# A change to a kernel

A Trainium2 kernel in raw Bass. Each change is traced through the code before it is run; then its result is given, and at the end why.

## The inputs

From the reference program:

~~~python
kernel_name = 'mk_sandwich_d2_jaxref_r4_b7c72c'
~~~

The reference program's inputs, by name, type and shape:

~~~text
L0_attn_x: float32 [8, 512, 512]
L0_ffn_factors: float32 [8, 512, 512]
L0_ffn_bias: float32 [512]
L1_attn_norm_scale: float32 [512]
L1_attn_split_scale: float32 [512]
L1_attn_Wq: float32 [512, 512]
L1_attn_Wk: float32 [128, 512]
L1_attn_Wv: float32 [128, 512]
L1_attn_Wo: float32 [512, 512]
L1_ffn_gate_w: float32 [1408, 512]
L1_ffn_up_w: float32 [1408, 512]
L1_ffn_down_w: float32 [512, 1408]
L1_ffn_gate_s: float32 [1408]
L1_ffn_up_s: float32 [1408]
L1_ffn_down_s: float32 [512]
~~~

## The kernel

This version passes the check below. Parts that the changes do not touch are left out, as marked.

~~~python
from contextlib import ExitStack
import concourse.bass as bass
from concourse import mybir
P = 128
B = 8
N = 512
T = N // P
HEADS = 8
GROUPS = 2
DH = 64
HPG = HEADS // GROUPS
INTER = 1408
# ... lines 13 to 23 left out
def tile_of(t, i):
    if isinstance(i, int):
        return t[:, i, :]
    return t[:, bass.ds(i, 1), :].rearrange("p a n -> p (a n)")
def rows_of(dram, b):
    if isinstance(b, int):
        return dram[b, :, :].rearrange("(t p) n -> p t n", p=P)
    return dram[bass.ds(b, 1), :, :].rearrange("a (t p) n -> p (a t) n", p=P)
def blocks_of(row):
    return row.rearrange("p (t c) -> p t c", t=T)
def products(nc, out, pairs):
    for n, (lhsT, rhs) in enumerate(pairs):
        last = nc.tensor.matmul(out, lhsT, rhs, start=(n == 0), stop=(n == len(pairs) - 1))
    return last
def wait_alone(eng, s, sem, value):
    eng.wait_ge(sem, value)
    if not isinstance(value, int):
# ... lines 41 to 67 left out
class FirstNorm:
    def __init__(self, nc, s, stack, name):
        def sb(what, shape):
            return stack.enter_context(nc.sbuf_tensor(f"{name}_{what}", shape, F32, side="right"))
        def sem(what):
            return s.stack.enter_context(nc.semaphore(f"{name}_{what}"))
# ... lines 74 to 89 left out
def attention_and_map(nc, s, resident, x_in, xt_in, factors, bias, x_out, attention_buffers, following):
    if True:
        def sb(name, shape, dt=F32):
            return resident.enter_context(nc.sbuf_tensor(name, shape, dt))
        def sem(name):
            return s.stack.enter_context(nc.semaphore("a0_" + name))
# ... lines 96 to 98 left out
        prob = sb("prob", [P, T, N])
# ... lines 100 to 128 left out
        ptl = [sb(f"ptl{p}", [P, T, N], F32R) for p in range(2)]
# ... lines 130 to 132 left out
        m_xn = [x_scaled, prob]
        m_xth, m_xtl = [xh[1], xth0], [xl[1], xtl0]
        mixed = xt
        score = [s.banks.enter_context(nc.psum_tensor(f"score{i}", [P, N], F32)) for i in range(2)]
        turned = [s.banks.enter_context(nc.psum_tensor(f"turned{i}", [P, N], F32)) for i in range(2)]
        context = [s.banks.enter_context(nc.psum_tensor(f"context{i}", [P, N], F32)) for i in range(T)]
        s.score, s.turned, s.output, s.side = score, turned, context[:2], context[2:]
# ... lines 140 to 151 left out
        turn_ready, hi_ready, lo_ready = sem("turn_ready"), sem("hi_ready"), sem("lo_ready")
# ... lines 153 to 156 left out
        m_turned, mix = score, [turned[0], turned[1], context[0], context[1]]
        def map_sem(name):
            return s.stack.enter_context(nc.semaphore("f0_" + name))
# ... lines 160 to 162 left out
        m_xn_ready, m_turn_ready, m_hi_ready, m_lo_ready = (
            map_sem("xn_ready"), map_sem("turn_ready"), map_sem("hi_ready"), map_sem("lo_ready"))
        mix_ready, mixed_ready, m_own_obn, m_ostats, m_opool, m_oscales = (
            map_sem("mix_ready"), map_sem("mixed_ready"), map_sem("own_obn"), map_sem("ostats"), map_sem("opool"),
# ... lines 167 to 170 left out
        s.first_map.mix_ready, s.first_map.mixed_ready, s.first_map.lo_ready = mix_ready, mixed_ready, m_lo_ready
        s.first_map.turn_ready, s.first_map.weights = m_turn_ready, weights
        s.first_map.ctx_normed, s.first_map.added = ctx_normed, m_added
        g, rest = s.g, s.first_map
# ... lines 175 to 178 left out
        def _(sp):
# ... lines 180 to 217 left out
            rest.store_last = store_last
        @block.gpsimd
        def _(pool):
# ... lines 221 to 231 left out
            def scaled_x(b, tiles):
                if b == 0:
                    pool.wait_ge(*((first_scaled, 1) if tiles[0] == 0 else (scales, 1)))
                elif tiles[0] == 0:
# ... lines 236 to 241 left out
            def probabilities(b, p, t):
                pool.wait_ge(inv_ready, b * T + t + 1)
                nc.gpsimd.tensor_scalar(prob[:, t, :], prob[:, t, :], inv_sum[:, p * T + t:p * T + t + 1],
# ... lines 245 to 282 left out
            def body(b, p, first, last):
# ... lines 284 to 297 left out
                elif not first:
# ... lines 299 to 304 left out
                elif not last:
# ... lines 306 to 309 left out
                elif not last:
# ... lines 311 to 342 left out
            rest.pool_body, rest.pool_end, rest.add = map_body, map_end, map_add
        @block.scalar
        def _(act):
# ... lines 346 to 354 left out
            def copy_upper(b, t):
                act.wait_ge(scored, b * T + t + 1)
                nc.scalar.copy(upper[t][:, :], score[t % 2][:, (t + 1) * P:]).then_inc(copied, 1)
            def exp(b, p, t):
# ... lines 359 to 361 left out
                nc.scalar.activation(prob[:, t, :], score[t % 2][:, :], ACT.Exp,
# ... lines 363 to 370 left out
            def hi_of_prob(b, p, g):
                act.wait_ge(turn_ready, b * T + g + 1)
                nc.scalar.copy(pth[p][:, :, block_at(g)], blocks_of(turned[g % 2][:, :])).then_inc(hi_ready, 1)
            def norm(b, t):
# ... lines 375 to 377 left out
                elif b * T + t >= 4:
# ... lines 379 to 391 left out
            def map_hi(b, p, t):
# ... lines 393 to 397 left out
                nc.scalar.copy(m_xth[p][:, :, block_at(t)], blocks_of(m_turned[t % 2][:, :])).then_inc(m_hi_ready, 1)
# ... lines 399 to 409 left out
            def body(b, p, first, last):
# ... lines 411 to 431 left out
                elif first:
# ... lines 433 to 438 left out
                elif first:
# ... lines 440 to 445 left out
                elif first:
# ... lines 447 to 453 left out
                elif not first:
# ... lines 455 to 475 left out
            def query_weights_hi(k):
# ... lines 477 to 479 left out
                nc.scalar.activation(g.wqh[:, k, :], s.prob[:, k, :], ACT.Identity,
# ... lines 481 to 500 left out
            rest.norm = map_norm
        @block.vector
        def _(dve):
            def tile_stats(b, t):
                if b == 0:
                    dve.wait_ge(first_x_loaded[t], 16)
                elif t == 0:
# ... lines 508 to 533 left out
            def maximum(b, p, t):
# ... lines 535 to 537 left out
                nc.vector.reduce_max(neg_max[:, p * T + t:p * T + t + 1], score[t % 2][:, :], AX,
# ... lines 539 to 543 left out
            def lo_of_prob(b, p, g):
                dve.wait_ge(hi_ready, b * T + g + 1)
                nc.vector.tensor_tensor(ptl[p][:, :, block_at(g)], blocks_of(turned[g % 2][:, :]),
                                        pth[p][:, :, block_at(g)].bitcast(F32), ALU.subtract).then_inc(lo_ready, 1)
# ... lines 548 to 576 left out
            def map_lo(b, p, t):
                dve.wait_ge(m_hi_ready, b * T + t + 1)
                nc.vector.tensor_tensor(m_xtl[p][:, :, block_at(t)], blocks_of(m_turned[t % 2][:, :]),
                                        m_xth[p][:, :, block_at(t)].bitcast(F32), ALU.subtract).then_inc(m_lo_ready, 1)
            def mixed_of(b, t):
# ... lines 582 to 586 left out
                nc.vector.scalar_tensor_tensor(out=mixed[:, t, :], in0=mix[t][:, :], scalar=RANK ** -0.5,
                                               in1=bias_rows[:, :], op0=ALU.mult, op1=ALU.add).then_inc(mixed_ready, 1)
            def map_tile_output_stats(b, t):
                dve.wait_ge(mixed_ready, b * T + t + 1)
# ... lines 591 to 606 left out
            def body(b, p, first, last):
# ... lines 608 to 627 left out
                elif not first:
# ... lines 629 to 658 left out
                elif first:
# ... lines 660 to 697 left out
            def query_weights_lo(k):
# ... lines 699 to 701 left out
                nc.vector.scalar_tensor_tensor(out=g.wql[:, k, :], in0=s.prob[:, k, :], scalar=s.feature[:, 3, k:k + 1],
# ... lines 703 to 749 left out
            rest.mixed_of, rest.tile_output_stats, rest.output_stats = mixed_of, map_tile_output_stats, map_output_stats
        @block.tensor
        def _(pe):
            def scores(b, p, t, first):
# ... lines 754 to 760 left out
                for r in range(t):
                    nc.tensor.transpose(score[t % 2][:, block_at(r)], upper[r][:, block_at(t - r - 1)],
                                        s.identity[:, :])
                for k in range(T):
                    if first and t == 0:
                        pe.wait_ge(xl_ready, k + 1)
                    for l, r in ((xh, xh), (xl, xh), (xh, xl)):
                        own = nc.tensor.matmul(score[t % 2][:, t * P:], l[p][:, k, block_at(t)], r[p][:, k, t * P:],
# ... lines 769 to 771 left out
            def turn(b, p, g, first):
                pe.wait_ge(prob_ready, b * T + g + 1)
                if not (first and g < 2):
                    pe.wait_ge(lo_ready, b * T + g - 1)
                for k in range(T):
                    last = nc.tensor.transpose(turned[g % 2][:, block_at(k)], prob[:, g, block_at(k)], s.identity[:, :])
                last.then_inc(turn_ready, 1)
            def contexts(b, p, t):
                if t == 0:
                    pe.wait_ge(xtl_ready, (b + 1) * T)
                    pe.wait_ge(lo_ready, (b + 1) * T)
                if b > 0:
                    pe.wait_ge(ctx_normed, (b - 1) * T + t + 1)
                products(nc, context[t][:, :],
                         [(l[p][:, k, block_at(t)], r[p][:, k, :])
                          for k in range(T) for l, r in ((xth, pth), (xtl, pth), (xth, ptl))]).then_inc(ctx_ready, 1)
# ... lines 788 to 808 left out
            def map_turn(b, p, t):
# ... lines 810 to 814 left out
                for k in range(T):
                    last = nc.tensor.transpose(m_turned[t % 2][:, block_at(k)], m_xn[p][:, t, block_at(k)],
                                               s.identity[:, :])
                last.then_inc(m_turn_ready, 1)
            def mixes(b, p, t):
# ... lines 820 to 825 left out
                if b > 0:
                    pe.wait_ge(mixed_ready, (b - 1) * T + t + 1)
# ... lines 828 to 843 left out
            rest.mixes = mixes
def prepare(nc, s):
    s.identity = s.stack.enter_context(nc.sbuf_tensor("identity", [P, P], F32))
# ... lines 847 to 851 left out
    with nc.Block() as block:
        @block.gpsimd
        def _(pool):
# ... lines 855 to 857 left out
            nc.gpsimd.memset(s.identity[:, :], 0.0).then_inc(zeroed, 1)
            pool.wait_ge(zeroed, 1)
            nc.gpsimd.affine_select(out=s.identity[:, :], in_=s.identity[:, :], compare_op=ALU.not_equal,
                                    fill=1.0, base=0, pattern=[[-1, P]], channel_multiplier=1)
HALF = (slice(0, DH), slice(DH, P))
UNITS = HEADS * T
# ... lines 864 to 883 stand in the diff
LOW_WEIGHTS = (14, 16, 18, 20, 22, 24)
INNER_FROM = 26
TILES_AHEAD = 2
assert max(LOW_WEIGHTS) < INNER_FROM
OUTPUT_WEIGHTS = (14, 16, 18, 20)
def side_schedule():
    shares, end = [], {}
    waiting = [(name, 1 if name[0] == "h" or name == "v" else 3 * T) for name in NAMES]
    at = room = 0
    for u in range(UNITS):
        shares.append([])
        room = min(room, 0) + (SHARE_BESIDE_OUT if (u - OUT_LAG) % T < 2 else SHARE if u < 6 * T else SHARE_AT_END)
        while waiting and room >= 0.5:
# ... lines 897 to 903 stand in the diff
                break
            step = min(count - at, max(1, int(room / cost + 0.5)))
            shares[u].append((name, at, at + step, at + step == count))
            room -= step * cost
            at += step
            if at == count:
                end[name] = u
                waiting.pop(0)
                at = 0
# ... lines 913 to 919 stand in the diff
ADD = [at + 1 for at in NORM]
# ... lines 921 to 937 stand in the diff
    return [name for name in NAMES if END[name] + min(lag, LAG.get(name, lag)) == u
            and side_runs(name, first, last, drain)]
def side_runs(name, first, last, drain):
    if name[0] == "w":
        return not first
    return not drain and (not last or name in IN_LAST)
BY_MAP = sum(MAP_PIECES)
def first_piece(b):
    return BY_MAP + sum(len(steps) for steps in STEP_PIECES[:b])
# ... lines 947 to 960 left out
def attention_fetch(nc, s, stack, norm_scale, split_scale, wq_t, wk_t, wv_t, wo_t, x_in):
    def sb(name, shape):
        return stack.enter_context(nc.sbuf_tensor("g_" + name, shape, F32, side="right"))
    s.prob = sb("prob", [P, T, N])
# ... lines 965 to 967 left out
    s.raw_k, s.raw_v = blocks_of(s.out_sum[:, 0, :]), blocks_of(s.out_sum[:, 1, :])
    s.piece_loaded = [s.stack.enter_context(nc.semaphore(f"f1_piece_loaded{i}")) for i in range(T + 2)]
    s.piece_read, s.lo_step, s.lo_turned = [
        s.stack.enter_context(nc.semaphore("f1_" + name)) for name in ("piece_read", "lo_step", "lo_turned")]
    s.w_loaded = s.stack.enter_context(nc.semaphore("a1_w_loaded"))
    s.x_first_loaded = s.stack.enter_context(nc.semaphore("a1_x_first_loaded"))
    def fetch(sp, when):
        if when == "start":
            for dst, src in ((s.prob[:, :, :], wq_t), (s.total[:, :, :], wo_t),
                             (blocks_of(s.out_sum[:, 0, :]), wk_t), (blocks_of(s.out_sum[:, 1, :]), wv_t)):
# ... lines 978 to 983 left out
def attention_tensors(nc, s, stack):
    def sb(name, shape, dt=F32):
        return stack.enter_context(nc.sbuf_tensor("g_" + name, shape, dt))
# ... lines 987 to 997 left out
    g.q = sb("q", [P, HEADS, N], F32R)
    g.pth, g.ptl = sb("pth", [P, 2, T, N], F32R), sb("ptl", [P, 2, T, N], F32R)
    g.woh, g.wol = sb("woh", [P, T, N], F32R), sb("wol", [P, T, N], F32R)
    g.v_lo_part = sb("v_lo_part", [DH, 2, N])
    g.v_turned = sb("v_turned", [P, N])
# ... lines 1003 to 1011 left out
    def sem(name):
        return s.stack.enter_context(nc.semaphore("a1_" + name))
# ... lines 1014 to 1017 left out
def grouped_attention(nc, s, x_in, x_out, gated, norm_in):
    if True:
        def sem(name):
            return s.stack.enter_context(nc.semaphore("a1_" + name))
        own, rest = s.g, s.first_map
        wqh, wql, wkh, wkl, wvh, wvl = own.wqh, own.wql, own.wkh, own.wkl, own.wvh, own.wvl
        woh, wol, hth, htl, res, h, q = own.woh, own.wol, own.hth, own.htl, own.res, own.h, own.q
        kh, kl, v, pth, ptl, oh, ol = own.kh, own.kl, own.v, own.pth, own.ptl, own.oh, own.ol
        v_lo_part, xn, v_turned = own.v_lo_part, own.xn, own.v_turned
        x, prob, total, out_sum, feature = s.x_pair, s.prob, s.total, s.out_sum, s.feature
        bn, mv = norm_in.bn, norm_in.mv
        lo_row = h[0:1, 0, 0:P]
        var, power, exponents = own.var, own.power, own.exponents
# ... lines 1031 to 1038 stand in the diff
        own_bn, stats, pool_step, scales = norm_in.own_bn, norm_in.stats, sem("pool_step"), sem("scales")
        h_ready, kept_ready, exponents_set = sem("h_ready"), sem("kept_ready"), sem("exponents_set")
        side_ready, side_hi, side_free = sem("side_ready"), sem("side_hi"), sem("side_free")
        scored, max_ready, exp_ready = sem("scored"), sem("max_ready"), sem("exp_ready")
        inv_ready, prob_ready = sem("inv_ready"), sem("prob_ready")
        turn_ready, hi_ready, lo_ready = sem("turn_ready"), sem("hi_ready"), sem("lo_ready")
        out_ready, part_ready, sum_ready = sem("out_ready"), sem("part_ready"), sem("sum_ready")
        oh_ready, ol_ready, k_repeated = sem("oh_ready"), sem("ol_ready"), sem("k_repeated")
        xn_ready, total_ready = sem("xn_ready"), sem("total_ready")
        ostats, opool, oscales = sem("ostats"), sem("opool"), sem("oscales")
        normed_ready, added = sem("normed_ready"), sem("added")
        last_added = sem("last_added")
        block = s.block
# ... lines 1052 to 1058 stand in the diff
                if isinstance(b, int) and b == B - 1:
                    sp.wait_ge(last_added, T)
                else:
                    sp.wait_ge(added, (b + 2) * T)
                sp.dma_start(rows_of(x_out, b), res[:, :, :]).then_inc(stored, 16)
            def body(b, p, first, last):
                def load_x(b, p):
# ... lines 1066 to 1078 left out
                if first:
                    repeat_k(-1, 1)
                    rest.store_last()
# ... lines 1082 to 1086 left out
                if last:
                    sp.wait_ge(s.lo_step, 1)
                    sp.dma_start(lo_row, s.lo_column).then_inc(s.lo_turned, 16)
                    sp.wait_ge(side_ready, side_use(b, "q3") + 1)
# ... lines 1091 to 1093 left out
                else:
                    n, end = first_piece(b), first_piece(b + 1)
                    sp.wait_ge(side_ready, side_use(b, "h3") + 1)
# ... lines 1097 to 1099 left out
                    for at in range(n + 2, end):
# ... lines 1101 to 1104 left out
            def repeat_k(b, p):
                sp.wait_ge(side_free, side_use(b, "k") + 1)
# ... lines 1107 to 1114 left out
            sp.wait_ge(scored, B * UNITS)
            gated.load_weights(sp, 2)
            sp.wait_ge(out_ready, B * HEADS - 1)
            gated.load_weights(sp, 3)
            sp.wait_ge(out_ready, B * HEADS)
            gated.load_weights(sp, 4)
            gated.load_weights(sp, 5)
            sp.wait_ge(side_ready, side_use(B, "wo3") + 1)
# ... lines 1123 to 1132 left out
        def _(pool):
# ... lines 1134 to 1136 left out
            def scales_of(b, p, part):
                at = b * 6
                if part == 0:
                    if not is_first(b):
                        pool.wait_ge(h_ready, b * T)
                        pool.wait_ge(kept_ready, b)
                        if not isinstance(b, int):
# ... lines 1144 to 1155 left out
                elif part == 1:
# ... lines 1157 to 1172 left out
            def normalise(g, u):
                wait_alone(pool, s, inv_ready, g + 1)
                at = u % 4
                nc.gpsimd.tensor_scalar(prob[:, at, :], prob[:, at, :], inv_sum[:, at:at + 1],
# ... lines 1177 to 1201 left out
            rest.pool_body(B - 2)
# ... lines 1203 to 1206 left out
            rest.pool_body(B - 1)
            rest.pool_end()
# ... lines 1209 to 1212 left out
            def step(b, p, u, first, last, drain):
                if u > 0 or not first:
                    if not drain or u == 0:
                        normalise(b * UNITS + u - 1, u + 3)
                if first and u - 1 in LAST_MAP:
                    rest.add(B - 1, LAST_MAP.index(u - 1))
                if first and u - 1 in OUTPUT_WEIGHTS:
                    output_weights_lo(OUTPUT_WEIGHTS.index(u - 1))
                for m, at in enumerate(CONVERT):
                    if at + 1 == u and not drain:
                        lo_of_output(b, m)
                    if at + 1 - UNITS == u and not first:
                        lo_of_output(b - 1, m)
                if u in RESIDUAL and not first:
                    residual(b - 1, 1 - p, RESIDUAL.index(u))
# ... lines 1228 to 1230 left out
                if u in ADD and not first and not drain:
                    add(b - 1, ADD.index(u))
                if not last and not drain:
                    if first and u in FIRST_SCALES:
                        scales_of(1, 1, FIRST_SCALES.index(u))
# ... lines 1236 to 1241 left out
            def body(b, p, first, last):
                for u in range(UNITS):
# ... lines 1244 to 1250 left out
            pool.wait_ge(out_ready, B * HEADS)
# ... lines 1252 to 1259 left out
        def _(act):
# ... lines 1261 to 1270 left out
            def hi_of(b, p, name):
                act.wait_ge(side_ready, side_use(b, name) + 1)
                src = side[side_at(b, name)]
                if name[0] == "h":
                    t = int(name[1])
                    last = nc.scalar.copy(hth[:, :, t * P:(t + 1) * P], blocks_of(src[:, :]))
                elif name[0] == "q":
# ... lines 1278 to 1280 left out
                elif name == "k":
                    for g in range(GROUPS):
                        last = nc.scalar.copy(kh[HALF[g], 1 - p, g, :], src[HALF[g], :])
                elif name == "vt":
                    last = nc.scalar.copy(v_turned[:, :], src[:, :])
# ... lines 1286 to 1289 left out
            def exp(g, u, first):
# ... lines 1291 to 1294 left out
                nc.scalar.activation(prob[:, at, :], score[u % 2][:, :], ACT.Exp, bias=neg_max[:, at:at + 1],
                                     scale=1.0, accum_out=row_sum[:, at:at + 1]).then_inc(exp_ready, 1)
            def v_lo_of(head, hd):
                act.wait_ge(out_ready, head + 1)
                nc.scalar.copy(v_lo_part[:, hd % 2, :], output[HALF[1], :]).then_inc(part_ready, 1)
            def output_weights_hi(k):
                if k == 0:
                    act.wait_ge(rest.mix_ready, B * T)
# ... lines 1303 to 1310 left out
            act.wait_ge(rest.weights, 2)
# ... lines 1312 to 1317 left out
            rest.norm(B - 2, 0)
            hi_of(-1, 1, "h2")
            rest.norm(B - 2, 1)
            hi_of(-1, 1, "h3")
            rest.norm(B - 2, 2)
            rest.norm(B - 2, 3)
            act.wait_ge(rest.turn_ready, B * T)
            hi_of(-1, 1, "k")
            act.wait_ge(rest.mix_ready, (B - 1) * T)
            hi_of(-1, 1, "q0")
            hi_of(-1, 1, "vt")
            def step(b, p, u, first, last, drain):
                g = b * UNITS + u
                turn_u = u - TURN_LAG
                if not (first and turn_u < 0) and not (drain and turn_u >= 0):
                    if turn_u % T == 0 and not (first and turn_u < 2 * T):
                        act.wait_ge(out_ready, b * HEADS + turn_u // T - 1)
# ... lines 1335 to 1341 stand in the diff
                if not drain:
                    exp(g, u, first)
                if first and u in LAST_MAP:
                    rest.norm(B - 1, LAST_MAP.index(u))
                if first and u in OUTPUT_WEIGHTS:
                    output_weights_hi(OUTPUT_WEIGHTS.index(u))
                done = u - OUT_LAG - 1
                if done % T == 0 and not (first and done < 0) and not (drain and done >= 0):
                    v_lo_of(b * HEADS + done // T, done // T)
                if u in NORM and not first:
                    norm(b - 1, NORM.index(u))
                if u in H and not drain:
                    h_of(b + 1, 1 - p, H.index(u))
                if last and not drain and u in HIGH_WEIGHTS:
                    gated.high_part(act, HIGH_WEIGHTS.index(u) // 3, HIGH_WEIGHTS.index(u) % 3)
            def body(b, p, first, last):
                for u in range(UNITS):
# ... lines 1359 to 1381 left out
        def _(dve):
# ... lines 1383 to 1399 left out
            def lo_of(b, p, name, part=None):
                dve.wait_ge(side_hi, side_split(b, name))
                if name == "vt":
                    dve.wait_ge(side_free, side_use(b, name))
                    dve.sem_inc(side_free, 1)
                    return
                src = side[side_at(b, name)]
                if name[0] == "h":
                    cols = slice(int(name[1]) * P, (int(name[1]) + 1) * P)
                    last = nc.vector.tensor_tensor(htl[:, :, cols], blocks_of(src[:, :]),
                                                   hth[:, :, cols].bitcast(F32), ALU.subtract)
                elif name[0] == "q":
                    m = int(name[1])
                    for e, half in (enumerate(HALF) if part is None else [(part, HALF[part])]):
                        last = nc.vector.tensor_tensor(q[HALF[1 - e], 2 * m + e, :], src[half, :],
                                                       q[half, 2 * m + e, :].bitcast(F32), ALU.subtract)
                elif name == "k":
                    for g in range(GROUPS):
                        last = nc.vector.tensor_tensor(kl[HALF[g], 1 - p, g, :], src[HALF[g], :],
                                                       kh[HALF[g], 1 - p, g, :].bitcast(F32), ALU.subtract)
                else:
                    last = nc.vector.tensor_tensor(v[:, p, :, :, DH:],
                                                   src[:, :].rearrange("p (t g d) -> p t g d", t=T, g=GROUPS),
                                                   v[:, p, :, :, 0:DH].bitcast(F32), ALU.subtract)
                if part != 0:
                    last.then_inc(side_free, 1)
            def total_of(b, use, t):
                dve.wait_ge(side_ready, use + 1)
                dve.wait_ge(xn_ready, b * T + t + 1)
                dve.wait_ge(added, b * T + t + 1)
                nc.vector.scalar_tensor_tensor(out=total[:, t, :], in0=mixed_bank(b, use)[:, :],
                                               scalar=kept[:, b % 2, 1, t:t + 1], in1=xn[:, t % 2, :],
                                               op0=ALU.add, op1=ALU.add).then_inc(side_free, 1)
                dve.wait_ge(side_free, use + 1)
# ... lines 1434 to 1439 left out
            def sum_of(b, hd):
                dve.wait_ge(part_ready, b * HEADS + hd + 1)
# ... lines 1442 to 1444 left out
                nc.vector.tensor_tensor(out_sum[HALF[hd % 2], m % T, :], output[HALF[0], :],
                                        v_lo_part[:, hd % 2, :], ALU.add).then_inc(sum_ready, 1)
            def hi_of_output(b, m):
                dve.wait_ge(sum_ready, b * HEADS + 2 * m + 2)
# ... lines 1449 to 1451 left out
            def mixed_of(t):
                rest.mixed_of(B - 1, t)
                rest.tile_output_stats(B - 1, t)
# ... lines 1455 to 1465 left out
            lo_of(-1, 1, "h0")
            lo_of(-1, 1, "h1")
            mixed_of(0)
            lo_of(-1, 1, "h2")
            lo_of(-1, 1, "h3")
            mixed_of(1)
            mixed_of(2)
            lo_of(-1, 1, "k")
            lo_of(-1, 1, "q0")
            lo_of(-1, 1, "vt")
            mixed_of(3)
            rest.output_stats(B - 1)
            def step(b, p, u, first, last, drain):
                g = b * UNITS + u
                if not drain:
                    dve.wait_ge(scored, g + 1)
                    at = u % 4
                    nc.vector.reduce_max(neg_max[:, at:at + 1], score[u % 2][:, :], AX,
                                         negate=True).then_inc(max_ready, 1)
                if (u > 0 or not first) and (not drain or u == 0):
                    at = (u - 1) % 4
                    dve.wait_ge(exp_ready, g)
                    nc.vector.reciprocal(inv_sum[:, at:at + 1], row_sum[:, at:at + 1]).then_inc(inv_ready, 1)
                for name in side_done(u, first, last, drain, 2):
                    if name in SPLIT:
                        lo_of(b, p, name, 0 if name == "q0" else None)
                if u == END["q0"] + 3 and side_runs("q0", first, last, drain):
                    lo_of(b, p, "q0", 1)
                turn_u = u - TURN_LAG
                if not (first and turn_u < 0) and not (drain and turn_u >= 0):
# ... lines 1496 to 1502 stand in the diff
                        total_of(b - 1, side_use(b, name), int(name[2]))
                done = u - SUM_LAG
                if done % T == 0 and not (first and done < 0) and not (drain and done >= 0):
                    hd = done // T
                    sum_of(b, hd)
                for m, at in enumerate(CONVERT):
                    if at == u and not drain:
                        hi_of_output(b, m)
                    if at - UNITS == u and not first:
                        hi_of_output(b - 1, m)
                if not last and not drain and u in STEP_PIECES[b]:
                    read_piece(nc, s, dve, first_piece(b) + STEP_PIECES[b].index(u))
                if last and not drain and u == LOW_COLUMN:
                    low_column()
                if last and not drain and u == LOW_COUNT:
                    low_count()
                if last and not drain and u in LOW_WEIGHTS:
                    gated.low_part(dve, LOW_WEIGHTS.index(u) // 3, LOW_WEIGHTS.index(u) % 3)
                for t in range(T):
                    if first and u == FIRST_STATS[t]:
                        stats_of(1, 1, t)
                    if u == STATS[t] and b < B - 1:
                        stats_of(b + 2, p, t)
            def body(b, p, first, last):
                for u in range(UNITS):
# ... lines 1528 to 1532 left out
            def last_total(t):
                total_of(B - 1, side_use(B, f"wo{t}"), t)
# ... lines 1535 to 1550 left out
            add_last(1)
            gated.hidden_of(dve, 0, 0, 2, True)
            add_last(2)
            add_last(3)
            gated.hi_of_hidden(dve, 0, 0, 2, True)
            gated.hidden_of(dve, 0, 0, 3, True)
            gated.hi_of_hidden(dve, 0, 0, 3, True)
# ... lines 1558 to 1591 stand in the diff
                    pe.wait_ge(ol_ready, (b + 1) * T)
                    if b == 1:
                        pe.wait_ge(own.wo_lo, T)
                for m in range(start, end):
                    k, n = m // 3, m % 3
                    if name in ("k", "vt"):
                        wh, wl = (wkh, wkl) if name == "k" else (wvh, wvl)
                        pairs = split(wh[:, k, :], wl[:, k, :], hth[:, k, :], htl[:, k, :])
                    else:
                        cols = slice(int(name[-1]) * P, (int(name[-1]) + 1) * P)
                        pairs = (split(wqh[:, k, cols], wql[:, k, cols], hth[:, k, :], htl[:, k, :])
                                 if name[0] == "q" else
                                 split(oh[:, k, cols], ol[:, k, cols], woh[:, k, :], wol[:, k, :]))
# ... lines 1605 to 1608 left out
            def last_mix(t):
                rest.mixes(B - 1, (B - 1) % 2, t)
            gated.pe_counts(pe)
            pe.wait_ge(rest.ctx_normed, B * T)
# ... lines 1613 to 1621 left out
            pe.wait_ge(own.wq_lo, T)
            side_share(-1, "q0", 0, 3 * T, True)
            side_share(-1, "vt", 0, 3 * T, True)
            last_mix(3)
            pe.wait_ge(rest.lo_ready, B * T)
            def step(b, p, u, first, last, drain):
                g = b * UNITS + u
# ... lines 1629 to 1641 stand in the diff
                    hd, row = u // T, u % T
                    if u == 0:
                        pe.wait_ge(side_free, side_use(b - 1, "q0") + 1)
                        pe.wait_ge(k_repeated, (b + 1) * 64)
                    elif u % (2 * T) == 0:
                        pe.wait_ge(side_free, side_use(b, f"q{u // (2 * T)}") + 1)
                    if not (first and u < 2):
                        pe.wait_ge(exp_ready, g - 1)
                    lhsT = q[:, hd, row * P:(row + 1) * P]
                    products(nc, score[u % 2][:, :], [(lhsT, kh[:, p, hd // HPG, :]), (lhsT, kl[:, p, hd // HPG, :])]
                             ).then_inc(scored, 1)
                out_u = u - OUT_LAG
                if out_u % T < 2 and not (first and out_u < 0) and not (drain and out_u >= 0):
                    hd = out_u // T
                    if out_u % T == 0:
                        pe.wait_ge(lo_ready, (b * HEADS + hd + 1) * T)
                        if not (first and hd == 0):
                            pe.wait_ge(sum_ready, b * HEADS + hd)
                    for t in (out_u % T * 2, out_u % T * 2 + 1):
                        lhsT = v[:, p if out_u >= 0 else 1 - p, t, hd % HEADS // HPG, :]
                        nc.tensor.matmul(output[:, :], lhsT, pth[:, hd % 2, t, :],
                                         start=(t == 0), stop=False)
                        mm = nc.tensor.matmul(output[:, :], lhsT, ptl[:, hd % 2, t, :], start=False,
                                              stop=(t == T - 1))
                    if t == T - 1:
                        mm.then_inc(out_ready, 1)
                if not drain:
                    for name, start, end, done in side_works(u, first, last, drain):
                        side_share(b, name, start, end, done)
            def body(b, p, first, last):
                for u in range(UNITS):
                    step(b, p, u, first, last, False)
            def last_steps(with_lo):
                halves = (range(0, 2), range(2, 4))
                for u in range(INNER_FROM, UNITS):
                    step(B - 1, (B - 1) % 2, u, False, True, False)
                    if u == INNER_FROM:
                        pe.wait_ge(side_free, side_use(B, "wo0") - 1)
                        gated.weights_of(pe, 0, with_lo)
                    if u == INNER_FROM + 2:
                        pe.wait_ge(side_free, side_use(B, "wo0"))
                    if u < INNER_FROM + 4:
                        gated.inner_part(pe, 0, 0, (u - INNER_FROM) // 2, halves[(u - INNER_FROM) % 2], with_lo)
                step(B, 0, 0, False, True, True)
                step(B, 0, 1, False, True, True)
                gated.weights_of(pe, 1, with_lo)
                pe.wait_ge(exp_ready, B * UNITS - 1)
                gated.inner_part(pe, 0, 1, 0, range(T), with_lo)
                step(B, 0, 2, False, True, True)
                pe.wait_ge(exp_ready, B * UNITS)
                gated.inner_part(pe, 0, 1, 1, halves[0], with_lo)
                step(B, 0, 3, False, True, True)
                gated.inner_part(pe, 0, 1, 1, halves[1], with_lo)
                step(B, 0, 5, False, True, True)
                step(B, 0, 6, False, True, True)
                gated.weights_of(pe, 2, with_lo)
                gated.inner_of(pe, 0, 0, 2, with_lo)
                for t in range(T):
                    side_share(B, f"wo{t}", 0, 3 * T, True)
# ... lines 1701 to 1707 stand in the diff
            for b in range(B - 1):
                body(b, b % 2, b == 0, False)
            for u in range(INNER_FROM):
                step(B - 1, (B - 1) % 2, u, False, True, False)
# ... lines 1712 to 1720 stand in the diff
def pair_at(p, i):
    return (p * INNER_PAIRS + T // 2 + i) % 2 * 2
def parts_done(i):
    return 3 * (i + 1) if i < TILES_AHEAD else 3 * TILES_AHEAD + i - TILES_AHEAD + 1
class Gated:
    def __init__(self, nc, s, stack, weights, gate_s, up_s, down_s, x_in, out, norm_in):
        self.nc, self.s, self.x_in, self.out, self.weights = nc, s, x_in, out, weights
        self.scale_in = (gate_s, up_s, down_s)
        g = s.g
        def sem(name):
            return s.stack.enter_context(nc.semaphore("f1_" + name))
        with ExitStack() as places:
            self.raw = self.tensors(nc, places, "raw_", F32).w
        own = self.tensors(nc, stack, "f_", F32R)
        w, xn_first, xn_second = own.w, own.xn_first, own.xn_second
        self.hidden, self.hh, self.hl, self.silu, self.y = own.hidden, own.hh, own.hl, own.silu, own.y
        self.obn, self.omv, self.ove, self.ors, self.oshift = own.obn, own.omv, own.ove, own.ors, own.oshift
        self.down_scale = own.down_scale
# ... lines 1739 to 1747 stand in the diff
        self.raw_loaded = [sem(f"raw_loaded{i}") for i in range(4)]
        self.x_loaded = [sem(f"x_loaded{p}") for p in range(2)]
        self.scale_loaded, self.wh_ready, self.wl_ready, self.stored = (
            sem("scale_loaded"), sem("wh_ready"), sem("wl_ready"), sem("stored"))
        self.xn_ready, self.turn_ready, self.th_ready, self.tl_ready = (
            sem("xn_ready"), sem("turn_ready"), sem("th_ready"), sem("tl_ready"))
# ... lines 1754 to 1759 left out
    def tensors(self, nc, stack, prefix, kind):
        def sb(name, shape, dt=F32):
            return stack.enter_context(nc.sbuf_tensor(prefix + name, shape, dt))
# ... lines 1763 to 1817 left out
        at = (i + p) % 2
# ... lines 1819 to 1860 left out
    def silu_of(self, act, b, p, i, first):
# ... lines 1862 to 1864 left out
        self.nc.scalar.activation(self.silu[:, (i + p) % 2, :], self.inner[pair_at(p, i)][:, :], ACT.Silu,
# ... lines 1866 to 1872 left out
    def hi_of_xt(self, act, b, p, t):
# ... lines 1874 to 1876 left out
        self.nc.scalar.copy(self.xth[:, :, t * P:(t + 1) * P],
                            blocks_of(self.inner[turn_bank(p, t)][:, :])).then_inc(self.th_ready, 1)
# ... lines 1879 to 1915 left out
    def hidden_of(self, dve, b, p, i, first):
# ... lines 1917 to 1920 left out
        at = (i + p) % 2
        self.nc.vector.scalar_tensor_tensor(out=self.hidden[:, at, :], in0=self.inner[pair_at(p, i) + 1][:, :],
# ... lines 1923 to 1925 left out
        at = (i + p) % 2
# ... lines 1927 to 1941 left out
    def lo_of_xt(self, dve, b, p, t):
        dve.wait_ge(self.th_ready, b * T + t + 1)
        cols = slice(t * P, (t + 1) * P)
        self.nc.vector.tensor_tensor(self.xtl[:, :, cols], blocks_of(self.inner[turn_bank(p, t)][:, :]),
                                     self.xth[:, :, cols].bitcast(F32), ALU.subtract).then_inc(self.tl_ready, 1)
    def y_of(self, dve, b, t):
        dve.wait_ge(self.down_used, (b + 1) * IT)
        dve.wait_ge(self.added, b * T + t + 1)
        self.nc.vector.tensor_tensor(self.y[:, t, :], self.down[t][:, :], self.down_scale[:, :],
# ... lines 1951 to 1993 left out
    def turn(self, pe, b, p, t):
        pe.wait_ge(self.xn_ready, b * T + t + 1)
        pe.wait_ge(self.hidden_ready, b * IT - 1 + t // 2)
        for k in range(T):
            cols = slice(k * P, (k + 1) * P)
            last = self.nc.tensor.transpose(self.inner[turn_bank(p, t)][:, cols], self.xn[t][:, cols],
                                            self.s.identity[:, :])
        last.then_inc(self.turn_ready, 1)
    def inner_part(self, pe, p, i, j, blocks, with_lo):
        w = self.w[i]
        for k in blocks:
            cols = slice(k * P, (k + 1) * P)
            pairs = [(w[:, 0, j, cols], self.xth[:, k, :]), (w[:, 0, j, cols], self.xtl[:, k, :])]
            if with_lo:
                pairs.append((w[:, 1, j, cols], self.xth[:, k, :]))
            for n, (lhsT, rhs) in enumerate(pairs):
                last = self.nc.tensor.matmul(self.inner[pair_at(p, i) + j][:, :], lhsT, rhs,
# ... lines 2011 to 2022 left out
    def down_of(self, pe, b, p, i, with_lo, bank_free=None):
# ... lines 2024 to 2026 left out
        at = (i + p) % 2
        for t in range(T):
            if bank_free is not None:
                pe.wait_ge(*bank_free[t])
            cols = slice(t * P, (t + 1) * P)
            hh, hl, wh, wl = self.hh[:, at, cols], self.hl[:, at, cols], self.w[i][:, 0, 2, :], self.w[i][:, 1, 2, :]
            halves = ((hh, wh), (hl, wh), (hh, wl)) if with_lo else ((hh, wh), (hl, wh))
            for n, (l, r) in enumerate(halves):
                last = self.nc.tensor.matmul(self.down[t][:, :], l, r, start=(i == 0 and n == 0),
# ... lines 2036 to 2056 left out
def four_blocks(nc, x_in, xt_in, factors, bias, norm_scale, split_scale, wq_t, wk_t, wv_t, wo_t,
# ... lines 2058 to 2060 left out
    with ExitStack() as stack:
# ... lines 2062 to 2066 left out
        with ExitStack() as tensors, ExitStack() as started, ExitStack() as banks, nc.Block() as s.block:
            s.banks = banks
            def attention_buffers():
# ... lines 2070 to 2073 left out
                s.x_pair = stack.enter_context(nc.sbuf_tensor("x_pair", [P, 2, T, N], F32, side="right"))
# ... lines 2075 to 2108 left out
~~~

## The check

Each version is built for the chip and then run in the instruction-level simulator with its race detector on. The run must end, and the outputs must be finite and agree with the reference within bounds. A version can fail by a data race, a semaphore race, a deadlock, NaN or inf, wrong values, a read of memory that it has not written, or a refusal by the build. The simulator fills memory that was never written with NaN and refuses most reads of bytes that still belong to an earlier tile. The race detector takes semaphore waits and drains, with what follows from them, as order. Queue order serves between TensorE's matmuls and transposes, except in the row-tile case below; on another engine it does not order a compute instruction's write after an earlier compute instruction's read, whatever the distance. It also counts as data races, when nothing orders them, two engines on one PSUM bank and 32-partition quadrant, reads included; two matmuls from different row tiles of one tiling mode into one bank and quadrant; and two Pool instructions in which different Q7 cores both read or both write the same 16 partitions, the cores being counted from each operand's start partition. A wait on an engine's compute instruction covers its earlier compute instructions. Most reads of SBUF or PSUM bytes last written under another tensor's name are refused, padding included.

## Change 1, to the kernel above

~~~diff
--- before.py
+++ after.py
@@ -864,20 +864,20 @@
 TURN_LAG = 4
 OUT_LAG = 9
 SUM_LAG = OUT_LAG + 2
-NAMES = ["v", "q1", "q2", "q3", "h0", "h1", "wo0", "wo1", "h2", "h3", "wo2", "k", "wo3", "q0", "vt"]
+NAMES = ["q1", "v", "q2", "h0", "q3", "h1", "wo0", "h2", "wo1", "h3", "wo2", "k", "wo3", "q0", "vt"]
 SPLIT = [name for name in NAMES if name[0] != "w"]
-OWN = ("v", "q1", "q2", "q3")
+OWN = ("q1", "v", "q2", "q3")
 IN_LAST = OWN + ("h0", "h1", "h2", "h3")
 FIRST_STATS, FIRST_SCALES = (0, 1, 2, 2), (3, 4)
-STATS = (16, 18, 21, 22)
+STATS = (15, 17, 18, 19)
 SCALES = (31, 0)
-H = (5, 6, 8, 11)
+H = (3, 4, 7, 10)
 CONVERT = (25, 26, 32, 39)
-SHARE, SHARE_AT_END, SHARE_BESIDE_OUT = 8, 7, 3
+SHARE, SHARE_AT_END, SHARE_BESIDE_OUT = 6, 6, 3
 LAST_MAP = (0, 1, 2, 3)
 PIECES = 3 * IT
 MAP_PIECES = (0, 0, 2, 2, 0, 0, 2, 2)
-STEP_PIECES = [(20, 26, 28, 30)] * 4 + [(20, 28, 30)] * 3
+STEP_PIECES = [(20, 22, 26, 28)] * 4 + [(20, 26, 28)] * 3
 assert sum(MAP_PIECES) + sum(len(steps) for steps in STEP_PIECES) == PIECES
 LOW_COLUMN, LOW_COUNT = 1, 4
 HIGH_WEIGHTS = (12, 13, 15, 17, 21, 24)
@@ -897,7 +897,7 @@
             name, count = waiting[0]
             cost = 2 if name[0] == "h" or name == "v" else 1
             i = NAMES.index(name)
-            earliest = [end[n] + (2 if n[0] == "w" else 3) for n in NAMES[max(i - 2, 0):max(i - 1, 0)] if n in end]
+            earliest = [end[n] + 3 for n in NAMES[max(i - 3, 0):max(i - 2, 0)] if n in end]
             earliest += {"wo0": [CONVERT[-1] - UNITS + 2], "k": [end.get("h3", 0) + 3],
                          "h0": [H[0] + 2], "h1": [H[1] + 2], "h2": [H[2] + 2], "h3": [H[3] + 2]}.get(name, [])
             if at == 0 and earliest and max(earliest) > u:
@@ -913,7 +913,8 @@
     assert not waiting
     return shares, end
 SHARES, END = side_schedule()
-AHEAD = len(SPLIT) - len(OWN)
+PROLOGUE = [name for name in SPLIT if name not in OWN]
+AHEAD = len(PROLOGUE)
 WO = [END[f"wo{t}"] for t in range(T)]
 RESIDUAL = [at - 1 for at in WO]
 NORM = [WO[1] + 4, WO[1] + 5, WO[3] + 4, WO[3] + 5]
@@ -921,17 +922,19 @@
 LAG = {"vt": 1}
 assert max(END[name] + LAG.get(name, 2) for name in SPLIT) < UNITS
 def side_at(b, name):
-    return side_use(b, name) % 2
+    return side_bank(side_use(b, name))
+def side_bank(use):
+    return use % 2 if use < AHEAD else 2 - (use - AHEAD) % 3
 def side_use(b, name):
     if isinstance(b, int) and b <= 0:
-        return AHEAD + b * len(SPLIT) + SPLIT.index(name)
+        return AHEAD + SPLIT.index(name) if b == 0 else PROLOGUE.index(name)
     j = NAMES.index(name)
     if isinstance(b, int) and b >= B - 1 and name[0] == "w":
         missing = [n for n in NAMES[:j] if n in SPLIT and (b == B or n not in IN_LAST)]
         j -= len(missing) + (len(SPLIT) - len(IN_LAST) if b == B else 0)
     return b * len(NAMES) + (AHEAD - T + j)
 def side_split(b, name):
-    return b * len(SPLIT) + (AHEAD + SPLIT.index(name) + 1)
+    return b * len(SPLIT) + (AHEAD + SPLIT.index(name) + 1) if b >= 0 else PROLOGUE.index(name) + 1
 def side_works(u, first, last, drain):
     return [w for w in SHARES[u] if side_runs(w[0], first, last, drain)]
 def side_done(u, first, last, drain, lag):
@@ -1031,8 +1034,8 @@
         shift, kept, rms, inv_rms, hs, hshift = own.shift, own.kept, own.rms, own.inv_rms, own.hs, own.hshift
         obn, omv, ove, ors, oshift = own.obn, own.omv, own.ove, own.ors, own.oshift
         neg_max, row_sum, inv_sum = own.neg_max, own.row_sum, own.inv_sum
-        score, side, output = s.score, s.side, s.output[0]
-        turned = [s.turned[0], s.turned[1], s.output[1]]
+        score, side, output = s.score, [s.side[0], s.side[1], s.output[1]], s.output[0]
+        turned = s.turned
         x_loaded = [s.x_first_loaded, sem("x_loaded1")]
         res_loaded, stored = sem("res_loaded"), sem("stored")
         s.attended_stored = stored
@@ -1052,7 +1055,7 @@
         def is_first(b):
             return isinstance(b, int) and b == 0
         def mixed_bank(b, use):
-            return (turned if b == B - 1 else side)[use % 2]
+            return turned[use % 2] if b == B - 1 else side[side_bank(use)]
         @block.sync
         def _(sp):
             def store(b):
@@ -1335,7 +1338,7 @@
                     act.wait_ge(turn_ready, g - TURN_LAG + 1)
                     at = turn_u % T
                     nc.scalar.copy(pth[:, (turn_u // T) % 2, :, at * P:(at + 1) * P],
-                                   blocks_of(turned[(g - TURN_LAG) % 3][:, :])).then_inc(hi_ready, 1)
+                                   blocks_of(turned[g % 2][:, :])).then_inc(hi_ready, 1)
                 for name in side_done(u, first, last, drain, 1):
                     if name in SPLIT:
                         hi_of(b, p, name)
@@ -1496,7 +1499,7 @@
                     dve.wait_ge(hi_ready, g - TURN_LAG + 1)
                     cols = slice(turn_u % T * P, (turn_u % T + 1) * P)
                     at = (turn_u // T) % 2
-                    nc.vector.tensor_tensor(ptl[:, at, :, cols], blocks_of(turned[(g - TURN_LAG) % 3][:, :]),
+                    nc.vector.tensor_tensor(ptl[:, at, :, cols], blocks_of(turned[g % 2][:, :]),
                                             pth[:, at, :, cols].bitcast(F32), ALU.subtract).then_inc(lo_ready, 1)
                 for name in side_done(u, first, last, drain, 1):
                     if name not in SPLIT:
@@ -1558,34 +1561,38 @@
             gated.dve_rest(dve)
         @block.tensor
         def _(pe):
-            def side_bank(use):
-                if not (isinstance(use, int) and use < 2):
+            def side_bank_free(b, use):
+                if use == AHEAD:
+                    pe.wait_ge(rest.mixed_ready, B * T)
+                elif use > AHEAD and b < B:
+                    pe.wait_ge(side_free, use - 2)
+                elif use >= 2:
                     pe.wait_ge(side_free, use - 1)
             def turn_h(b, use, t):
-                side_bank(use)
+                side_bank_free(b - 1, use)
                 pe.wait_ge(h_ready, b * T + t + 1)
                 for k in range(T):
                     cols = slice(k * P, (k + 1) * P)
-                    last = nc.tensor.transpose(side[use % 2][:, cols], h[:, t % 2, cols], s.identity[:, :])
+                    last = nc.tensor.transpose(side[side_bank(use)][:, cols], h[:, t % 2, cols], s.identity[:, :])
                 last.then_inc(side_ready, 1)
             def turn_v(b, use):
-                side_bank(use)
+                side_bank_free(b, use)
                 pe.wait_ge(side_hi, side_split(b - 1, "vt"))
                 for t in range(T):
                     cols = slice(t * P, (t + 1) * P)
-                    last = nc.tensor.transpose(side[use % 2][:, cols], v_turned[:, cols], s.identity[:, :])
+                    last = nc.tensor.transpose(side[side_bank(use)][:, cols], v_turned[:, cols], s.identity[:, :])
                 last.then_inc(side_ready, 1)
             def split(lh, ll, rh, rl):
                 return ((lh, rh), (ll, rh), (lh, rl))
             def side_share(b, name, start, end, done):
                 use = side_use(b, name)
-                out = mixed_bank(b - 1, use) if name[0] == "w" else side[use % 2]
+                out = mixed_bank(b - 1, use) if name[0] == "w" else side[side_bank(use)]
                 if name[0] == "h":
                     return turn_h(b + 1, use, int(name[1]))
                 if name == "v":
                     return turn_v(b, use)
                 if start == 0:
-                    side_bank(use)
+                    side_bank_free(b, use)
                 if name == "k" and start == 0:
                     pe.wait_ge(side_free, side_use(b, "h3") + 1)
                 if name == "wo0" and start == 0:
@@ -1629,13 +1636,13 @@
                 turn_u = u - TURN_LAG
                 if not (first and turn_u < 0) and not (drain and turn_u >= 0):
                     pe.wait_ge(prob_ready, g - TURN_LAG + 1)
-                    if first and turn_u < 3:
-                        pe.wait_ge(rest.mixed_ready, (B - 1) * T + (1, 2, 4)[turn_u])
+                    if first and turn_u < 2:
+                        pe.wait_ge(rest.mixed_ready, (B - 1) * T + turn_u + 1)
                     else:
-                        pe.wait_ge(lo_ready, g - TURN_LAG - 2)
+                        pe.wait_ge(lo_ready, g - TURN_LAG - 1)
                     for k in range(T):
                         cols = slice(k * P, (k + 1) * P)
-                        mm = nc.tensor.transpose(turned[(g - TURN_LAG) % 3][:, cols], prob[:, turn_u % 4, cols],
+                        mm = nc.tensor.transpose(turned[g % 2][:, cols], prob[:, turn_u % 4, cols],
                                                  s.identity[:, :])
                     mm.then_inc(turn_ready, 1)
                 if not drain:
@@ -1701,7 +1708,7 @@
                 gated.weights_of(pe, 3, with_lo)
                 gated.inner_of(pe, 0, 0, 3, with_lo)
                 gated.down_of(pe, 0, 0, 0, with_lo, (
-                    (sum_ready, B * HEADS), (lo_ready, B * UNITS),
+                    (sum_ready, B * HEADS), (side_free, side_use(B - 1, "wo2")),
                     (side_free, side_use(B, "wo2") + 1), (side_free, side_use(B, "wo3") + 1)))
                 gated.down_of(pe, 0, 0, 1, with_lo)
                 gated.pe_rest(pe, with_lo)
@@ -1712,9 +1719,9 @@
             pe.wait_ge(s.lo_step, 3)
             lo_count = pe.value_load(s.lo_counts, min_val=0, max_val=1)
             with pe.If(lo_count > 0):
+                last_steps(True)
+            with pe.Else():
                 last_steps(False)
-            with pe.Else():
-                last_steps(True)
 INNER_PAIRS = IT + T // 2
 def turn_bank(p, t):
     return (p * INNER_PAIRS + t // 2) % 2 * 2 + t % 2
@@ -1739,9 +1746,10 @@
         self.w, self.xn = w, [xn_first[:, 0, :], xn_first[:, 1, :], xn_second[:, 0, :], xn_second[:, 1, :]]
         self.inner_scale = g.bits[:, 0:2 * IT].rearrange("p (a i) -> p a i", a=2)
         self.x, self.xth, self.xtl = s.x_pair, g.hth, g.htl
-        first = side_use(B - 1, "wo2") % 2
-        self.inner = [s.side[first], s.side[1 - first], s.score[0], s.score[1]]
-        self.down = [s.output[0], s.output[1], s.turned[0], s.turned[1]]
+        side = [s.side[0], s.side[1], s.output[1]]
+        last = side_use(B - 1, "wo3")
+        self.inner = [side[side_bank(last - 1)], side[side_bank(last)], s.score[0], s.score[1]]
+        self.down = [s.output[0], side[side_bank(last - 2)], s.turned[0], s.turned[1]]
         self.bn, self.mv, self.ve, self.rs, self.shift = norm_in.bn, norm_in.mv, norm_in.ve, norm_in.rs, norm_in.shift
         self.own_bn, self.stats, self.pool_step, self.scales = (
             norm_in.own_bn, norm_in.stats, norm_in.pool_step, norm_in.scales)
~~~

### Trace

1. Diff inventory.
- NAMES, OWN: the order of side works becomes q1, v, q2, h0, q3, h1, wo0, h2, wo1, h3, wo2, k, wo3, q0, vt. Before, q3 preceded h0.
- STATS, H, SHARE and STEP_PIECES: new step numbers for DVE stats, Act h and piece reads.
- side_schedule: `earliest` now looks three names back.
- PROLOGUE, AHEAD, side_bank, side_use, side_split: use numbers, with three side banks from use 7 on.
- side, turned: `output[1]` moves from the turned set to the side set; mixed_bank follows.
- Act and DVE turn copies: `turned[g % 2]`.
- PE: side_bank_free thresholds, and bank indices in turn_h, turn_v and side_share.
- PE turn: mixed_ready for two turns, then `lo_ready, g - TURN_LAG - 1`.
- down_of bank_free: the second entry becomes side_free.
- If/Else on lo_count: branches exchanged.
- Gated.inner and Gated.down: banks chosen from the last uses.

2. The counts. IT = 1408/128 = 11, so PIECES = 33. MAP_PIECES sums to 8, and the steps give 4*4 + 3*3 = 25; together 33, so the assertion holds.

3. The schedule by hand. Room is 3 where u%4 is 1 or 2, otherwise 6.
- u0: q1 6; u1: 3; u2: 3, end q1 = 2.
- u3: v (cost 2), end 3, then q2 4; u4: q2 6; u5: q2 2, end 5, room 1.
- Still u5: h0 has earliest max(end q1 + 3 = 5, H[0]+2 = 5) = 5, so it runs, end 5, room -1.
- u6: room 2, q3 has earliest end v + 3 = 6 and takes m 0..1. u7: m 2..7. u8: m 8..11, end q3 = 8, then h1, end 8.
- wo0 9..11, h2 12, wo1 12..15, h3 15, wo2 15..18, k 18..20, wo3 20..23, q0 23..26, vt 26..28.
The largest end plus lag is 29 for vt and 28 for q0, so the assertion below 32 holds.

4. Bank numbering at the seam. Prologue uses are h0 0, h1 1, h2 2, h3 3, k 4, q0 5, vt 6, with AHEAD = 7. Block 0's q1 is use 7, bank 2 (`output[1]`), guarded by `pe.wait_ge(rest.mixed_ready, B * T)`. v is use 8, bank 1, last held by q0 (use 5), and waits side_free 6. q2 is use 9, bank 0, last held by vt (use 6), and waits side_free 7. A middle use n waits n - 2, which frees use n - 3. These agree.

5. The turn banks. PE turn n = g - 4 reuses the bank of turn n - 2 and needs lo_ready n - 1 = g - 5, which is the wait written. Parity of g and n is the same, so Act and DVE address the same bank.

6. Can H[0] = 3 stall block 0, since scales part 1 is on Pool at step 4? Pool step 4 first does normalise(3), needing inv_ready 4, hence exp_ready 4. Act issues exp(3) and then norm(B-1, 3) before h_of in step 3. DVE step 4 takes its max and reciprocal before any wait on Act's step 4. PE step 4 needs only exp_ready 3 for its score. On the printed lines Pool gets through, so no cycle appears here; the inside of h_of is left out.

7. h0 now runs before q3: does something still read what h0's split overwrites? In block b, h0 means `turn_h(b + 1, use, int(name[1]))`, data of the next block. Act then runs hi_of at END + 1 = 6:
`last = nc.scalar.copy(hth[:, :, t * P:(t + 1) * P], blocks_of(src[:, :]))`.
With t = 0 it writes columns 0..127 of all four k rows of hth. The indexing carries no parity, so there is one hth for every block.

8. What does q3 read? side_share passes `split(wqh[:, k, cols], wql[:, k, cols], hth[:, k, :], htl[:, k, :])`, the full 512 columns. Which block's h is wanted? PE step 24 waits `side_use(b, f"q{u // (2 * T)}") + 1` with u // 8 = 3, and steps 24 to 31 use q heads 6 and 7 for block b. So q3 needs block b's h, whole, during steps 6, 7 and 8.

9. Is Act's copy ordered after q3? hi_of's only wait is `act.wait_ge(side_ready, side_use(b, name) + 1)`, h0's own count, reached by PE's transposes in step 5. Earlier in Act step 6 stands turn_ready g - 3, met by PE's transposes at the start of step 6, before the q3 share. The out_ready wait does not apply at turn_u = 2. Nothing makes Act wait for q3's matmuls.
Does PE wait the other way? PE step 7 needs exp_ready g - 1 = 6 in block 0, meaning exp(0..5), and Act's exp(5) precedes the step 6 copy. So q3's m 0..7 at PE steps 6 and 7 are unordered with Act's write of hth[:, :, 0:128]. At PE step 8 the wait is exp_ready 7, behind exp(6), which Act issues after hi_of. Semaphore completion then puts the h0 write before m 8..11, so those matmuls surely multiply next-block data in token columns 0..127.

10. Low half: DVE's lo_of h0 at step 7 writes `htl[:, :, cols]` after side_hi only, and q3 reads htl[:, k, :] at steps 6 to 8. The same overlap exists. In the old order q3 was before h0 on TensorE, and its in-order matmuls were covered by h0's side_ready; that cover is gone. h1 follows q3's last share, so h1 to h3 keep it.

11. Could h0 be skipped in block 0? side_runs excludes only names starting with "w" when first, so the overlap occurs in block 0.

12. The exchanged branches. low_count and the meaning of lo_counts are left out, so which branch is right cannot be told. It runs only in block 7, after the overlap above. The Gated banks: wo3 and its two predecessors occupy three distinct side banks, so inner and down do not alias.

13. Weighing. The hth write by ScalarE against TensorE reads of q3 has no ordering in the first block, on every schedule, and the race detector should name it before any comparison of outputs. Wrong q values for heads 6 and 7 would follow behind it. The forecast is a data race on hth, with htl alike.

Verdict before the run: it fails with a data race (chance of passing: 4 in 100).

### Result

The version failed with a data race.

~~~text
RaceCondition: Single-core race (core 0)
READ(g_hth) without proper synchronization with prior op WRITE(g_hth) which is Activation instruction #323, but this READ is only synchronized with Activation instructions through #316.
Prior Instruction I-5672 : ACT TensorCopy wait:S[a1_side_ready]>=11 out=[dt.float32r@g_hth_set:[[2048, 128], [512, 4], [1, 128]]] in=[dt.float32@context1_set:[[512, 128], [1, 512]]]  update:S[a1_side_hi]++1
Current Instruction I-10978 :  PE Matmult wait:S[a1_side_free]>=9 out=[dt.float32@context3_set:[[512, 128], [1, 512]]] in=[dt.float32r@g_hth_set:[[2048, 128], [1, 512]], dt.float32r@g_wqh_set+384:[[2048, 128], [1, 128]]] start_tensor_calc=True stop_tensor_calc=False tile_size=(128, 128) tile_position=(0, 0) 
~~~

## Trying a fix

Step 9 found it: Activation #323, h0's copy after a1_side_ready 11, writes g_hth while q3 reads it at wqh+384, behind side_free 9. Putting q3 before h0 restores the cover. H follows: entry 0 also outran LOW_COUNT on h slot 0 (lo_row); entry 2 needs h0 turned.

~~~diff
--- before.py
+++ after.py
@@ -865,5 +865,5 @@
 OUT_LAG = 9
 SUM_LAG = OUT_LAG + 2
-NAMES = ["q1", "v", "q2", "h0", "q3", "h1", "wo0", "h2", "wo1", "h3", "wo2", "k", "wo3", "q0", "vt"]
+NAMES = ["q1", "v", "q2", "q3", "h0", "h1", "wo0", "h2", "wo1", "h3", "wo2", "k", "wo3", "q0", "vt"]
 SPLIT = [name for name in NAMES if name[0] != "w"]
 OWN = ("q1", "v", "q2", "q3")
@@ -872,5 +872,5 @@
 STATS = (15, 17, 18, 19)
 SCALES = (31, 0)
-H = (3, 4, 7, 10)
+H = (5, 6, 9, 10)
 CONVERT = (25, 26, 32, 39)
 SHARE, SHARE_AT_END, SHARE_BESIDE_OUT = 6, 6, 3
~~~

q3 now ends at step 8 and h0's transposes follow on TensorE, so h0's side_ready covers q3's reads. The schedule recounts to vt ending at 30, plus lag 1, below 32; DVE still frees uses in order. With H[0] = 5, exp(5) waits behind low_count on DVE. The exchanged lo_count branches and the left-out waits in h_of remain the main risk. Chance of passing: 66 in 100.

The patched version passed the check.

The pass bears out putting q3 before h0, which cures the race; the patched version was not run on a chip. The two readings behind the `H` edit, `lo_row` and "entry 2 needs h0 turned", rest on left-out lines, and no run tested that hunk alone. The change's early h0 is given up, and wo0 starts no earlier than step 11. Moving the `END["q0"] + 3` test before the `side_done` loop in DVE's `step` (not run) would remove the deadlock described below without any change to NAMES.

## Why change 1 failed

The stated check lets a wait on an engine's compute instruction cover that engine's earlier compute instructions; the Trainium skill's TensorE page agrees that matmuls complete in program order. In the order `"q3", "h0"` the unchanged `hi_of` was protected by that. With h0 first, its `side_ready` wait was met by transposes issued before q3's matmuls, so it no longer covered q3's reads.

A chip would be harmed too (not run). Step 8 waits for exp(6), issued after the overwrite, so m = 9 and 10 must read next-block h in columns 0..127.

The trace in hindsight. The trace's forecast was right. Steps 7 to 9 decided it: one `hth`, q3 still needing block b, and no wait that puts Act's copy after q3's reads.

Step 9 is false in "surely multiply next-block data in token columns 0..127" for all of m 8..11. By `split`, n = 2 reads `htl`; m = 8 and 11 are such products, and exp(6) does not cover DVE's step 7 write. Only m = 9 and 10 are certain.

Step 10 is false in "at steps 6 to 8": step 6 runs m 0 and 1, both on `hth`. The `htl` reads are m 2, 5, 8 and 11, in steps 7 and 8. That second race is real, and the patched version's order removes it as well.

The trace also missed a deadlock behind the race. By its step 3, q0 ends at 26 and vt at 28, so DVE reaches both vt's `lo_of` and q0's second half in step 29. vt's `dve.wait_ge(side_free, side_use(b, name))` stands first and needs the increment that q0's second half posts after it. The tries did not name it, but the new order of NAMES also removes it: q0 ends at 27 and vt at 30, so q0's second half runs in step 30 and vt's `lo_of` in step 31.

Steps 6 and 12 rested partly on left-out lines. The patched version keeps the exchanged branches and the Gated banks, and its pass speaks for them in this check only. The kernel before the change passed the same check with the branches the other way round, so the check does not tell which arrangement is right.

To carry over. When work sharing a single-buffered operand is reordered, list the reads of the old contents and check that the waits before the overwrite, with what follows from them, cover every one of those reads. Of TensorE's own reads, a transpose's semaphore covers those issued up to that transpose and none issued after it.
